# A change to a kernel

A Trainium2 kernel in raw Bass. Each change is traced through the code before it is run; then its result is given, and at the end why.

## The inputs

The reference program's inputs, by name, type and shape:

~~~text
x: float32 [8, 256, 256]
ctx_1024: float32 [8, 120, 256]
mask_BxSxS2_bk1: bool [8, 256, 120]
L0_xattn_Wq: float32 [256, 1024]
L0_xattn_bq: float32 [1024]
L0_xattn_Wk: float32 [256, 1024]
L0_xattn_bk: float32 [1024]
L0_xattn_Wv: float32 [256, 1024]
L0_xattn_bv: float32 [1024]
L0_xattn_Wo: float32 [1024, 256]
L0_xattn_bo: float32 [256]
L0_ffn_Wg: float32 [256, 8]
L0_ffn_W1: float32 [8, 256, 1024]
L0_ffn_b1: float32 [8, 1024]
L0_ffn_W2: float32 [8, 1024, 256]
L0_ffn_b2: float32 [8, 256]
L0_ffn_Ws1: float32 [256, 1024]
L0_ffn_bs1: float32 [1024]
L0_ffn_Ws2: float32 [1024, 256]
L0_ffn_bs2: float32 [256]
~~~

## The kernel

This version passes the check below. Parts that the changes do not touch are left out, as marked.

~~~python
import concourse.bass as bass
from concourse import mybir
from contextlib import ExitStack
F32 = mybir.dt.float32
F32R = mybir.dt.float32r
BF16 = mybir.dt.bfloat16
I32 = mybir.dt.int32
U32 = mybir.dt.uint32
U8 = mybir.dt.uint8
ALU = mybir.AluOpType
ACT = mybir.ActivationFunctionType
AX = mybir.AxisListType
def xattn_moe_kernel(nc, x, ctx_in, mask, wq, bq, wk, bk, wv, bv, wo, bo,
                     wg, w1, b1, w2, b2, ws1, bs1, ws2, bs2, out):
    B, S, C = x.shape
    SK = ctx_in.shape[1]
    HD = wq.shape[1]
    D = 64
    P = 128
    KC = C // P
    PAIRS = HD // P
    TILES = B * S // P
    GB = 2
    G = B // GB
    GT = TILES // G
    QT = S // P
    GW = GT * P
    N = G * PAIRS
# ... lines 29 to 31 left out
    NE = wg.shape[1]
    F = w1.shape[2]
    NF = F // P
    TE = TILES * NE
    NBLK = 2 * TILES + NE - 1
    NOBODY = B * S
    ROW = C + 9
    MASKED = -1e30
    U = 4
    XU = 6
    WCOLS = KC * HD
    HALF = HD // 2
    NBIAS = 3 * PAIRS + NF + NE * NF
    es = ExitStack()
    with es:
        def sem(name):
            return es.enter_context(nc.semaphore(name))
        def sb(name, shape, dt, stack=es):
            return stack.enter_context(nc.sbuf_tensor(name, shape, dt))
# ... lines 51 to 57 stand in the diff
        wq_lo, wq_hi = sb("wq_lo", [P, WCOLS], F32R, w), sb("wq_hi", [P, WCOLS], F32R, w)
        wo_lo, wo_hi = sb("wo_lo", [P, WCOLS], F32R, w), sb("wo_hi", [P, WCOLS], F32R, w)
        w.close()
        wv_raw, _wv = sb("wv_raw", [P, WCOLS], F32), sb("wv_rest", [P, WCOLS], F32)
        wk_raw, _wk = sb("wk_raw", [P, WCOLS], F32), sb("wk_rest", [P, WCOLS], F32)
        wq_raw, w1b1 = sb("wq_raw", [P, WCOLS], F32), sb("w1b1", [P, WCOLS], F32)
        wo_raw, w1b3 = sb("wo_raw", [P, WCOLS], F32), sb("w1b3", [P, WCOLS], F32)
        aT_hi = sb("aT_hi", [P, PAIRS, GW], F32R)
        aT_lo = sb("aT_lo", [P, PAIRS, GW], F32R)
        xT_hi = sb("xT_hi", [P, KC, GW], F32R)
        xT_lo = sb("xT_lo", [P, KC, GW], F32R)
        xg = sb("xg", [P, GT, C], F32)
        bias_t = sb("bias_t", [P, NBIAS], F32)
        brows = sb("brows", [NBIAS, P], F32)
        bo_bc = sb("bo_bc", [P, C], F32)
        bs2_bc = sb("bs2_bc", [P, C], F32)
        padrow = sb("padrow", [P, ROW], F32)
        startsi = sb("startsi", [P, NE], I32)
        ebi = sb("ebi", [P, 2, NBLK], I32)
        lg = sb("lg", [P, TILES, NE], F32)
# ... lines 78 to 86 left out
        epst = sb("epst", [P, GT], F32)
        nmax = sb("nmax", [P, 2, 2, GT], F32)
        ssum = sb("ssum", [P, 2, 2, GT], F32)
        rsum = sb("rsum", [P, 2, 2, GT], F32)
        below = sb("below", [P, P], BF16)
        onesb = sb("onesb", [P, P], BF16)
# ... lines 93 to 98 stand in the diff
        zg_lo = sb("zg_lo", [P, G - 1, KC, GW], F32R, z)
        a = ExitStack()
        ctxb = sb("ctxb", [SK, GB, C], F32, a)
        masku = sb("masku", [P, GT, SK], U8, a)
        maskb = sb("maskb", [P, GT, SK], BF16, a)
        cT_hi = sb("cT_hi", [P, KC, GB * SK], F32R, a)
        cT_lo = sb("cT_lo", [P, KC, GB * SK], F32R, a)
        vals = sb("vals", [SK, GB, HD], F32, a)
        qh = sb("qh", [P, 2, GW], F32, a)
        kh = sb("kh", [P, 2, GB * SK], F32, a)
        pT = sb("pT", [SK, 2, GT, P], F32, a)
# ... lines 110 to 115 stand in the diff
        xsT = sb("xsT", [P, 2, KC, P], F32, zm)
        yb = sb("yb", [P, 2, C], F32, zm)
        yw = sb("yw", [P, 2, C], F32, zm)
# ... lines 119 to 125 stand in the diff
        assign = sb("assign", [P, NE, TILES], BF16, am)
        inc = sb("inc", [P, NE, TILES], F32, am)
        pos = sb("pos", [P, NE, TILES], F32, am)
        falling = sb("falling", [P, NE], F32, am)
        blockno = sb("blockno", [P, NBLK], F32, am)
        cnti = sb("cnti", [P, NE], I32, am)
        blocks = sb("blocks", [P, NE], F32, am)
        ends = sb("ends", [P, NE], F32, am)
        starts = sb("starts", [P, NE], F32, am)
        cmpb = sb("cmpb", [P, NBLK, NE - 1], F32, am)
        ebf = sb("ebf", [P, NBLK], F32, am)
        place = sb("place", [P, 2, TILES], I32, am)
        nop = sb("nop", [P, 1], F32, am)
        am.close()
        zm.close()
        ps = ExitStack()
# ... lines 142 to 145 left out
        bank_t = [pb("bank_t0"), pb("bank_t1")]
        ps.close()
        bank_d = [bank_q, bank_k, bank_t[0], bank_t[1]]
        bank_h, bank_x, bank_y = bank_s, bank_o, bank_m
        names = """pad padded ve brow_in b_t biased bo_in bq_s xg_in mask_in ctx_in w_hi w_lo w_lo_pool wg_in wg_s bs2_in bs2_s const zeros iot
# ... lines 151 to 157 stand in the diff
        xs_in = [sem(f"xs_in{i}") for i in range(XU)]
        x_v = x.rearrange("b (t p) c -> p (b t) c", p=P)
        m_v = mask.rearrange("b (t p) k -> p (b t) k", p=P)
        ctx_v = ctx_in.rearrange("b k c -> k b c")
        out_f = out.rearrange("b s c -> (b s) c")
        out_v = out.rearrange("b (t p) c -> p (b t) c", p=P)
        rows_v = lambda w: w.rearrange("(k p) n -> p k n", p=P)
        halves = lambda t, h: t[:, :].rearrange("p (k n) -> p k n", k=KC)[:, :, h * HALF:(h + 1) * HALF]
        PIECES = []
        for name, h in (("k", 0), ("q", 0), ("v", 0), ("v", 1), ("q", 1), ("k", 1)):
            src, homes = {"q": (wq, (wq_raw, wq_lo, wq_hi)), "k": (wk, (wk_raw, wk_lo, wk_hi)), "v": (wv, (wv_raw, wv_lo, wv_hi))}[name]
            PIECES.append((rows_v(src)[:, :, h * HALF:(h + 1) * HALF],) + tuple(halves(t, h) for t in homes))
        PIECES.append((rows_v(wo),) + tuple(t[:, :].rearrange("p (k n) -> p k n", n=C) for t in (wo_raw, wo_lo, wo_hi)))
# ... lines 171 to 176 stand in the diff
        b1_all = bias_t[:, 3 * PAIRS + NF:].rearrange("p (e f) -> p e f", e=NE)
        def x_banks(g):
            return bank_q, bank_k if g else bank_o
        def zT(lo, g):
            if g == G - 1:
                return xT_lo if lo else xT_hi
            return (zg_lo if lo else zg_hi)[:, g, :, :]
        def three(o, st, mo, first, last):
            nc.tensor.matmul(o, st(0), mo(0), start=first, stop=False)
            nc.tensor.matmul(o, st(0), mo(1), start=False, stop=False)
            return nc.tensor.matmul(o, st(1), mo(0), start=False, stop=last)
# ... lines 188 to 193 left out
        POOL_LO = NF + NF // 2
# ... lines 195 to 199 left out
        at_assign, at_exp = [], []
        with nc.Block() as block:
            @block.sync
            def _(sp):
                def load_piece(i):
# ... lines 205 to 211 stand in the diff
                sp.dma_start(xg[:, :, :], x_v[:, 0:GT, :]).then_inc(s["xg_in"], 16)
                sp.dma_start(ctxb[:, :, :], ctx_v[:, 0:GB, :]).then_inc(s["ctx_in"], 16)
                for i in range(2):
                    load_piece(i)
# ... lines 216 to 240 stand in the diff
                    e = sp.value_load(ebi[0:1, 0, i:i + 1], min_val=0, max_val=NE - 1)
                    sp.dma_start(w1_home[i], w1[bass.ds(e, 1), :, :].rearrange("a (k p) n -> p (a k) n", p=P)).then_inc(w1_in[i], 16)
                store(1)
                sp.wait_ge(s["hp"], 3 * NF)
                sp.dma_start(b2_bc[:, :, :], b2.rearrange("(a e) c -> a e c", a=1).broadcast_to([P, NE, C])).then_inc(s["b2in"], 16)
                store(2)
# ... lines 247 to 257 stand in the diff
            def _(pool):
                pool.dma_start(bo_bc[:, :], bo.rearrange("(a n) -> a n", a=1).broadcast_to([P, C])).then_inc(s["bo_in"], 16)
                pool.dma_start(bs2_bc[:, :], bs2.rearrange("(a n) -> a n", a=1).broadcast_to([P, C])).then_inc(s["bs2_in"], 16)
                def rsqrt(stat):
                    pool.wait_ge(s["dv_ag"], stat * GT + GT)
# ... lines 263 to 265 left out
                def add_row(dst, src, row, done):
                    nc.gpsimd.tensor_tensor(dst, src, row[:, :].rearrange("p (a c) -> p a c", a=1).broadcast_to([P, 2, C]),
                                            ALU.add).then_inc(s[done], 1)
                def add_bo(g, h):
                    add_row(xall[:, g * GT + 2 * h:g * GT + 2 * h + 2, :], xg[:, 2 * h:2 * h + 2, :], bo_bc, "xbo")
# ... lines 271 to 274 left out
                def piece_lo(i, part=slice(None)):
                    pool.wait_ge(s["w_hi"], i + 1 + (part.start or 0) // 2)
                    raw, low, high = (v[:, part, :] for v in PIECES[i][1:])
                    nc.gpsimd.tensor_tensor(low, raw, high.bitcast(F32), ALU.subtract).then_inc(s["w_lo_pool"], 1)
                def scale(n):
                    for h in range(2):
                        pool.wait_ge(s["rc"], 2 * n + h + 1)
# ... lines 282 to 287 stand in the diff
                    nc.gpsimd.tensor_tensor(low[:, q], raw[:, q], high[:, q].bitcast(F32), ALU.subtract).then_inc(s[name + "_lo"], 1)
                nc.gpsimd.memset(mhalf[:, :], -0.5).then_inc(s["zeros"], 1)
                nc.gpsimd.memset(epst[:, :], EPS).then_inc(s["zeros"], 1)
                nc.gpsimd.memset(ident[:, :], 0.0).then_inc(s["zeros"], 1)
                nc.gpsimd.memset(identb[:, :], 0.0).then_inc(s["zeros"], 1)
# ... lines 293 to 299 left out
                pool.wait_ge(s["xg_in"], 16)
# ... lines 301 to 305 left out
                nc.gpsimd.iota(iotas[:, NE:NE + TILES], pattern=[[P, TILES]], base=0, channel_multiplier=1).then_inc(s["iot"], 1)
                nc.gpsimd.iota(iotas[:, NE + TILES:], pattern=[[1, NBLK]], base=0, channel_multiplier=0).then_inc(s["iot"], 1)
# ... lines 308 to 310 left out
                nc.gpsimd.memset(padrow[:, :], 0.0).then_inc(s["pad"], 1)
# ... lines 312 to 315 left out
                pool.wait_ge(s["pad"], 1)
                nc.gpsimd.memset(padrow[:, C:C + 1].bitcast(I32), NOBODY).then_inc(s["pad"], 1)
                for n in range(N):
                    g, p = n // PAIRS, n % PAIRS
                    scale(n)
                    if n in (1, 4, 5, 6):
                        c = (1, 4, 5, 6).index(n)
                        piece_lo(6, slice(2 * c, 2 * c + 2))
# ... lines 324 to 327 left out
                    if g + 1 < G and p in (2, 3):
                        pool.wait_ge(s["xg_in"], 16 * (g + 2))
                        add_bo(g + 1, p - 2)
                    if g + 1 < G and p == 4:
                        rsqrt(ln1_stat(g + 1))
                    if g and p in ((5, 6) if g + 1 < G else (3, 4)):
# ... lines 334 to 339 stand in the diff
                def hidden_lo(n):
                    pool.wait_ge(s["h_hi"], n + 1)
                    nc.gpsimd.tensor_tensor(hT_lo[:, n % NF, :], sh[:, n % 2, :], hT_hi[:, n % NF, :].bitcast(F32),
                                            ALU.subtract).then_inc(s["h_lo_pool"], 1)
                hidden_lo(0)
# ... lines 345 to 349 left out
                pool.wait_ge(s["placed"], 1)
                pool.wait_ge(s["padded"], 16)
                for t in range(TILES):
                    for c in range(2):
                        nc.gpsimd.indirect_dma_start(
                            out=slots, out_offset=bass.IndirectOffsetOnAxis(ap=place[:, c, t:t + 1].bitcast(U32), axis=0),
                            in_=xrows[:, t, :], in_offset=None).then_inc(s["scat"], 16)
                nc.gpsimd.memset(nop[:, :], 0.0).then_inc(s["nopped"], 1)
                last_token = pool.to_reg(B * S - 1)
                pool.wait_ge(s["outst"], 16 * G)
                for i in range(NBLK):
                    pool.wait_ge(s["yw_s"], i + 1)
                    if i:
                        pool.wait_ge(s["added"], 16 * i)
                    pool.wait_ge(s["nopped"], i + 1)
                    nc.gpsimd.tensor_tensor(nop[:, :], nop[:, :], nop[:, :], ALU.add).then_inc(s["nopped"], 1)
                    nc.gpsimd.indirect_dma_start(
                        out=out_f, out_offset=bass.IndirectOffsetOnAxis(ap=xs[:, i % XU, C:C + 1].bitcast(U32), axis=0),
                        in_=yw[:, i % 2, :], in_offset=None, bounds_check=last_token, oob_is_err=False,
                        compute_op=ALU.add).then_inc(s["added"], 16)
                pool.wait_ge(s["added"], 16 * NBLK)
            @block.vector
            def _(dve):
# ... lines 373 to 380 left out
                def normalize(tile, done, stat, dst, tiles=range(GT)):
                    dve.wait_ge(s["dv_rs"], stat + 1)
                    for t in tiles:
                        nc.vector.tensor_scalar(dst(t), tile(t), mv[:, t, 0:1], rstd[:, t:t + 1],
                                                ALU.subtract, ALU.mult).then_inc(s[done], 1)
                def piece_lo(i):
                    dve.wait_ge(s["w_hi"], i + 1)
                    _, raw, low, high = PIECES[i]
                    nc.vector.tensor_tensor(low, raw, high.bitcast(F32), ALU.subtract).then_inc(s["w_lo"], 1)
                def add_mask(g):
                    if g:
                        dve.wait_ge(s["sc"], g * PAIRS)
                    dve.wait_ge(s["mask_in"], 16 * (g + 1))
                    nc.vector.tensor_scalar(maskb[:, :, :], masku[:, :, :],
                                            MASKED, None, ALU.mult).then_inc(s["mb"], 1)
                def x_turned(g):
                    for k in range(KC):
                        dve.wait_ge(s["xt_hi"], g * KC + k + 1)
                        nc.vector.tensor_tensor(xT_lo[:, k, :], x_banks(g)[k][:, :], xT_hi[:, k, :].bitcast(F32),
                                                ALU.subtract).then_inc(s["xt_lo"], 1)
                def c_turned(g):
                    dve.wait_ge(s["ct_hi"], g + 1)
                    nc.vector.tensor_tensor(cT_lo[:, :, :].rearrange("p k n -> p (k n)"), bank_m[:, 0:KC * GB * SK],
                                            cT_hi[:, :, :].bitcast(F32).rearrange("p k n -> p (k n)"),
                                            ALU.subtract).then_inc(s["ct_lo"], 1)
                def values(g, h):
                    dve.wait_ge(s["vp"], 4 * g + 2 * h + 2)
                    nc.vector.tensor_copy(vals[:, 1, h * 512:(h + 1) * 512], (bank_m if g else bank_o, bank_t[1])[h][0:SK, :]).then_inc(s["v_dve"], 1)
                def k_out(n):
# ... lines 410 to 412 left out
                    nc.vector.tensor_scalar(kh[:, n % 2, :], bank_k[:, 0:GB * SK], bqk[:, 1, n % PAIRS:n % PAIRS + 1], None,
# ... lines 414 to 422 left out
                def pt_out(n):
                    for h in range(2):
                        dve.wait_ge(s["tp"], 2 * n + h + 1)
                        if n:
                            dve.wait_ge(s["pv"], n)
                        nc.vector.tensor_copy(pT[:, h, :, :].rearrange("p t q -> p (t q)"), bank_t[h][0:SK, :]).then_inc(s["pt"], 1)
                def a_lo(n):
                    dve.wait_ge(s["a_hi"], n + 1)
                    p = n % PAIRS
                    nc.vector.scalar_tensor_tensor(out=aT_lo[:, p, :], in0=bank_o[:, :], scalar=bqk[:, 2, p:p + 1],
                                                   in1=aT_hi[:, p, :].bitcast(F32), op0=ALU.add, op1=ALU.subtract).then_inc(s["a_lo"], 1)
                def residual(g, h):
                    dve.wait_ge(s["wo_d"], 2 * g + h + 1)
                    dve.wait_ge(s["xbo"], 2 * g + 2)
# ... lines 437 to 439 left out
                def z_lo(g, k, bank):
                    dve.wait_ge(s["z_hi"], g * KC + k + 1)
                    nc.vector.tensor_tensor(zT(1, g)[:, k, :], bank[:, :], zT(0, g)[:, k, :].bitcast(F32), ALU.subtract).then_inc(s["z_lo"], 1)
# ... lines 443 to 448 left out
                dve.wait_ge(s["xg_in"], 16)
# ... lines 450 to 460 left out
                for n in range(N):
# ... lines 462 to 491 left out
                    if n == 1:
                        dve.wait_ge(s["wg_in"], 17)
                        nc.vector.tensor_tensor(wg_lo[:, :, :], wg_raw[:, :, :], wg_hi[:, :, :].bitcast(F32), ALU.subtract).then_inc(s["wg_s"], 1)
# ... lines 495 to 503 left out
                    if g + 1 < G and p == 3:
                        dve.wait_ge(s["xg_in"], 16 * (g + 2))
# ... lines 506 to 509 left out
                    if g + 1 < G and p == 5:
                        dve.wait_ge(s["xbo"], 2 * (g + 2))
# ... lines 512 to 519 left out
                def link(ins):
                    steps[0] += 1
                    ins.then_inc(s["rdve"], 1)
                    dve.wait_ge(s["rdve"], steps[0])
                def over(v, n):
                    return v.rearrange("p (t a) -> p t a", a=1).broadcast_to([P, v.shape[1], n])
                dve.wait_ge(s["pv"], N)
                dve.wait_ge(s["iot"], 8)
                link(nc.vector.tensor_copy(falling[:, :], iotas[:, 0:NE]))
                link(nc.vector.tensor_copy(xrows[:, :, C].bitcast(I32), iotas[:, NE:NE + TILES]))
                link(nc.vector.tensor_copy(blockno[:, :], iotas[:, NE + TILES:]))
# ... lines 531 to 541 left out
                link(nc.vector.tensor_tensor(rt["d"][:, :, :], lg[:, :, :], over(rm["m"][:, :], NE), ALU.subtract))
                at_exp.append(steps[0])
                dve.wait_ge(s["rexp"], 1)
                link(nc.vector.tensor_reduce(rm["sum"][:, :], rt["p"][:, :, :], AX.X, ALU.add))
                link(nc.vector.reciprocal(rm["rs"][:, :], rm["sum"][:, :]))
                link(nc.vector.tensor_tensor(rt["p"][:, :, :], rt["p"][:, :, :], over(rm["rs"][:, :], NE), ALU.mult))
                fall = falling[:, :].rearrange("p (a e) -> p a e", a=1).broadcast_to([P, TILES, NE])
# ... lines 549 to 564 left out
                link(nc.vector.tensor_tensor(rm["w2"][:, :], rm["m2"][:, :], rm["rden"][:, :], ALU.mult))
                link(nc.vector.tensor_tensor(rt["eq"][:, :, :], rt["oh1"][:, :, :], over(rm["w1"][:, :], NE), ALU.mult))
                link(nc.vector.tensor_tensor(rt["tmp"][:, :, :], rt["oh2"][:, :, :], over(rm["w2"][:, :], NE), ALU.mult))
                link(nc.vector.tensor_tensor(xrows[:, :, C + 1:C + 1 + NE], rt["eq"][:, :, :], rt["tmp"][:, :, :], ALU.add))
                dve.wait_ge(s["rpre"], 1)
                pre = bank_m[:, 0:TE].rearrange("p (e t) -> p e t", t=TILES)
                tot = bank_m[:, TE:2 * TE].rearrange("p (e t) -> p e t", t=TILES)
                flat1 = lambda v: v.rearrange("p e t -> p (e t)")
                link(nc.vector.tensor_tensor_scan(flat1(inc[:, :, :]), flat1(reset[:, :, :]), bank_m[:, TE:2 * TE], 0.0, ALU.mult, ALU.add))
                link(nc.vector.tensor_scalar(cnti[:, :], inc[:, :, TILES - 1], float(P - 1), None, ALU.add))
# ... lines 575 to 577 left out
                link(nc.vector.tensor_tensor(starts[:, :], ends[:, :], blocks[:, :], ALU.subtract))
                link(nc.vector.tensor_tensor(pos[:, :, :], inc[:, :, :], tot, ALU.subtract))
                link(nc.vector.tensor_tensor(pos[:, :, :], pos[:, :, :], pre, ALU.add))
                link(nc.vector.scalar_tensor_tensor(out=pos[:, :, :], in0=over(starts[:, :], TILES), scalar=float(P),
# ... lines 582 to 587 left out
                nc.vector.tensor_copy(startsi[:, :], starts[:, :]).then_inc(s["placed"], 1)
                link(nc.vector.tensor_tensor(cmpb[:, :, :], over(blockno[:, :], NE - 1),
                                             starts[:, 1:NE].rearrange("p (a e) -> p a e", a=1).broadcast_to([P, NBLK, NE - 1]), ALU.is_ge))
                link(nc.vector.tensor_reduce(ebf[:, :], cmpb[:, :, :], AX.X, ALU.add))
                link(nc.vector.tensor_copy(ebi[:, 0, :], ebf[:, :]))
                dve.wait_ge(s["placed"], 1)
                nc.vector.tensor_scalar(ebi[:, 1, :], ebi[:, 0, :], 1, None, ALU.bitwise_and).then_inc(s["ebready"], 1)
                def shared_sum(g):
                    for t in range(GT):
                        dve.wait_ge(s["yp"], GT * g + t + 1)
# ... lines 598 to 600 left out
                        nc.vector.scalar_tensor_tensor(out=xa, in0=bank_d[t][:, 0:C], scalar=SHARED, in1=xa,
                                                       op0=ALU.mult, op1=ALU.add).then_inc(s["ysum"], 1)
                for g in range(G):
                    for f in range(NF):
                        n = g * NF + f
                        if n >= POOL_LO:
                            dve.wait_ge(s["h_hi"], n + 1)
                            nc.vector.tensor_tensor(hT_lo[:, f, :], sh[:, n % 2, :], hT_hi[:, f, :].bitcast(F32),
                                                    ALU.subtract).then_inc(s["h_lo_dve"], 1)
                        if g and f == (3 if g == 1 else 1):
                            shared_sum(g - 1)
                shared_sum(G - 1)
# ... lines 613 to 623 stand in the diff
                                            ALU.add).then_inc(s["yadd"], 1)
                    if i >= 2:
                        dve.wait_ge(s["added"], 16 * (i - 1))
                    dve.wait_ge(s["yadd"], i + 1)
# ... lines 628 to 634 stand in the diff
                row = 0
                for v in (bq, bk, bv, bs1):
                    r = v.rearrange("(a p) -> a p", p=P)
                    act.dma_start(brows[row:row + r.shape[0], :], r).then_inc(s["brow_in"], 16)
                    row += r.shape[0]
                act.dma_start(brows[row:, :], b1.rearrange("e (f p) -> (e f) p", p=P)).then_inc(s["brow_in"], 16)
                act.dma_start(wg_raw[:, :, :], wg.rearrange("(k p) n -> p k n", p=P)).then_inc(s["wg_in"], 16)
                def piece_hi(i, part=slice(None)):
                    act.wait_ge(wraw_in[i], 16)
                    nc.scalar.activation(PIECES[i][3][:, part, :], PIECES[i][1][:, part, :], ACT.Copy).then_inc(s["w_hi"], 1)
                def x_turned(g):
                    for k in range(KC):
                        act.wait_ge(s["xt"], g * KC + k + 1)
                        nc.scalar.activation(xT_hi[:, k, :], x_banks(g)[k][:, :], ACT.Copy).then_inc(s["xt_hi"], 1)
                def c_turned(g):
                    act.wait_ge(s["ct"], g + 1)
                    nc.scalar.activation(cT_hi[:, :, :], bank_m[:, 0:KC * GB * SK], ACT.Copy).then_inc(s["ct_hi"], 1)
                def values(g, h):
                    act.wait_ge(s["vp"], 4 * g + 2 * h + 1)
                    nc.scalar.activation(vals[:, 0, h * 512:(h + 1) * 512], (bank_m, bank_t[0])[h][0:SK, :], ACT.Copy).then_inc(s["v_act"], 1)
# ... lines 655 to 660 left out
                def exps(n):
                    for h in range(2):
# ... lines 663 to 665 left out
                        for t in range(GT):
                            st = (slice(None), n % 2, h, slice(t, t + 1))
                            last = nc.scalar.activation(pr[:, n % 2, h, t, :], bank_s[h][:, t * SK:(t + 1) * SK], ACT.Exp,
                                                        bias=nmax[st], accum_out=ssum[st])
                        last.then_inc(s["ex"], 1)
                def a_hi(n):
                    act.wait_ge(s["pv"], n + 1)
# ... lines 673 to 678 stand in the diff
                    nc.scalar.activation(lg[:, g * GT:(g + 1) * GT, :], bank_m[:, 0:GT * NE], ACT.Copy).then_inc(s["lgc"], 1)
                def shared_hi(name, raw, high, c):
                    act.wait_ge(s[name + "_in"], 16)
                    q = slice(c * 512, (c + 1) * 512)
                    nc.scalar.activation(high[:, q], raw[:, q], ACT.Copy).then_inc(s[name + "_hi"], 1)
# ... lines 684 to 688 left out
                nc.scalar.activation(bias_t[:, :], bank_s[1][:, 0:NBIAS], ACT.Copy).then_inc(s["biased"], 1)
# ... lines 690 to 693 left out
                for n in range(N):
# ... lines 695 to 707 left out
                    if n == 0:
# ... lines 709 to 712 left out
                        nc.scalar.activation(wg_hi[:, :, :], wg_raw[:, :, :], ACT.Copy).then_inc(s["wg_in"], 1)
                    if n in (1, 4, 5, 6):
                        c = (1, 4, 5, 6).index(n)
                        piece_hi(6, slice(2 * c, 2 * c + 2))
# ... lines 717 to 723 left out
                    if g + 1 == G and 2 <= p < 6:
                        shared_hi("ws1", wv_raw, wv_hi, p - 2)
                a_hi(N - 2)
                logits_out(G - 2)
                a_hi(N - 1)
                for c in range(4):
                    shared_hi("ws2", wk_raw, wk_hi, c)
                for n in range(G * NF):
                    f = n % NF
# ... lines 733 to 737 left out
                    nc.scalar.activation(hT_hi[:, f, :], sh[:, n % 2, :], ACT.Copy).then_inc(s["h_hi"], 1)
# ... lines 739 to 741 left out
                    if n == NF - 1:
                        act.wait_ge(s["rdve"], at_exp[0])
                        nc.scalar.activation(rt["p"][:, :, :], rt["d"][:, :, :], ACT.Exp).then_inc(s["rexp"], 1)
                act.wait_ge(s["ebready"], 1)
                def load(i):
                    if i >= XU:
                        act.wait_ge(s["added"], 16 * (i - XU + 1))
                    act.dma_start(xs[:, i % XU, :], slots[i * P:(i + 1) * P, :]).then_inc(xs_in[i % XU], 16)
                    e = act.value_load(ebi[0:1, 0, i:i + 1], min_val=0, max_val=NE - 1)
                    act.dma_start(w1_home[i % U], w1[bass.ds(e, 1), :, :].rearrange("a (k p) n -> p (a k) n", p=P)).then_inc(w1_in[i % U], 16)
                def silu(i):
                    act.wait_ge(s["b1_c"], i + 1)
                    for h in range(2):
                        act.wait_ge(s["g1"], 2 * i + h + 1)
                        for c in range(NF // 2):
                            f = h * NF // 2 + c
# ... lines 758 to 763 stand in the diff
                rows_t(0)
                silu(0)
                rows_t(1)
                for i in range(NBLK):
                    if i + 1 < NBLK:
                        silu(i + 1)
                    if i + 2 < NBLK:
                        rows_t(i + 2)
                    if i + 3 < NBLK:
                        load(i + 3)
            @block.tensor
            def _(pe):
                def turn_rows(g):
# ... lines 777 to 780 left out
                    for k in range(KC):
                        for t in range(GT):
                            src = xg[:, t, k * P:(k + 1) * P] if g else xrows[:, t, k * P:(k + 1) * P]
                            last = nc.tensor.transpose(x_banks(g)[k][:, t * P:(t + 1) * P], src, ident[:, :])
                        last.then_inc(s["xt"], 1)
                def turn_context(g):
                    pe.wait_ge(s["ctx_in"], 16 * (g + 1))
                    if g >= 2:
                        pe.wait_ge(s["lgc"], g - 1)
                    for k in range(KC):
                        for b in range(GB):
                            o = (k * GB + b) * SK
                            last = nc.tensor.transpose(bank_m[:, o:o + SK], ctxb[:, b, k * P:(k + 1) * P], ident[0:SK, 0:SK])
                    last.then_inc(s["ct"], 1)
# ... lines 795 to 797 left out
                def project_values(g, h, b):
# ... lines 799 to 804 left out
                    for k in range(KC):
                        last = three((bank_m if g or b == 0 else bank_o, bank_t[b])[h][0:SK, :],
                                     lambda lo: (cT_lo if lo else cT_hi)[:, k, b * SK:(b + 1) * SK],
                                     lambda lo: cols(wv_lo if lo else wv_hi, HD)[:, k, h * 512:(h + 1) * 512], k == 0, k == KC - 1)
                    last.then_inc(s["vp"], 1)
                def query(n):
# ... lines 811 to 817 left out
                    for k in range(KC):
                        if p == 0:
                            pe.wait_ge(s["xt_lo"], g * KC + k + 1)
                        last = three(bank_q[:, :], lambda lo: cols(wq_lo if lo else wq_hi, HD)[:, k, p * P:(p + 1) * P],
                                     lambda lo: (xT_lo if lo else xT_hi)[:, k, :], k == 0, k == KC - 1)
                    last.then_inc(s["qk_q"], 1)
                def key(n):
# ... lines 825 to 833 left out
                    for k in range(KC):
                        last = three(bank_k[:, 0:GB * SK], lambda lo: cols(wk_lo if lo else wk_hi, HD)[:, k, p * P:(p + 1) * P],
                                     lambda lo: (cT_lo if lo else cT_hi)[:, k, :], k == 0, k == KC - 1)
                    last.then_inc(s["qk_k"], 1)
# ... lines 838 to 840 left out
                def scores(n):
                    pe.wait_ge(s["q_s"], n + 1)
                    pe.wait_ge(s["k_s"], n + 1)
                    if n % PAIRS == 0:
                        pe.wait_ge(s["mb"], n // PAIRS + 1)
# ... lines 846 to 849 left out
                    for t in range(GT):
                        b = t // QT
                        for h in range(2):
                            r = slice(h * D, (h + 1) * D)
                            last = nc.tensor.matmul(bank_s[h][:, t * SK:(t + 1) * SK], qh[r, n % 2, t * P:(t + 1) * P],
                                                    kh[r, n % 2, b * SK:(b + 1) * SK], start=False, stop=t == GT - 1)
                    last.then_inc(s["sc"], 1)
                def transposes(n):
                    for h in range(2):
# ... lines 859 to 863 left out
                        for t in range(GT):
                            last = nc.tensor.transpose(bank_t[h][0:SK, t * P:(t + 1) * P], pr[:, n % 2, h, t, :], ident[:, :])
                        last.then_inc(s["tp"], 1)
                def attend(n):
# ... lines 868 to 876 left out
                    for b in range(GB):
                        for h in range(2):
                            c = (2 * p + h) * D
                            last = nc.tensor.matmul(bank_o[h * D:(h + 1) * D, b * S:(b + 1) * S], vals[:, b, c:c + D],
                                                    pT[:, h, b * QT:(b + 1) * QT, :], start=True, stop=True)
                    last.then_inc(s["pv"], 1)
                def project_out(g):
# ... lines 884 to 888 left out
                    for h in range(2):
                        for t in range(2):
                            for p in range(PAIRS):
# ... lines 892 to 894 left out
                                last = three((bank_m, bank_o)[h][:, t * C:(t + 1) * C], lambda lo: (aT_lo if lo else aT_hi)[:, p, q],
                                             lambda lo: cols(wo_lo if lo else wo_hi, C)[:, p, :], p == 0, p == PAIRS - 1)
                        last.then_inc(s["wo_d"], 1)
                def z_turn(g, k, bank):
# ... lines 899 to 901 left out
                    for t in range(GT):
                        last = nc.tensor.transpose(bank[:, t * P:(t + 1) * P], xrows[:, g * GT + t, k * P:(k + 1) * P], ident[:, :])
                    last.then_inc(s["ztp"], 1)
                def logits(g):
                    pe.wait_ge(s["z_lo"], g * KC + KC)
                    pe.wait_ge(s["wg_s"], 1)
                    for t in range(GT):
                        for k in range(KC):
                            last = three(bank_m[:, t * NE:(t + 1) * NE], lambda lo: zT(lo, g)[:, k, t * P:(t + 1) * P],
                                         lambda lo: (wg_lo if lo else wg_hi)[:, k, :], k == 0, k == KC - 1)
                    last.then_inc(s["lgt"], 1)
# ... lines 913 to 921 left out
                for n in range(N):
# ... lines 923 to 925 left out
                    if n == 0:
                        qk(1)
                        for h in range(2):
                            for b in range(GB):
# ... lines 930 to 950 left out
                    if p == 0 and g:
                        for b in range(GB):
# ... lines 953 to 955 left out
                transposes(N - 1)
                attend(N - 1)
                project_out(G - 1)
                def up(n):
                    g, f = n // NF, n % NF
                    if n >= 2:
                        pe.wait_ge(s["silu"], n - 1)
                    else:
                        pe.wait_ge(s["ex"], 2 * N)
                        pe.wait_ge(s["ws1_lo"], 4)
                    for k in range(KC):
                        last = three(bank_s[n % 2][:, :], lambda lo: cols(wv_lo if lo else wv_hi, F)[:, k, f * P:(f + 1) * P],
                                     lambda lo: zT(lo, g)[:, k, :], k == 0, k == KC - 1)
                    last.then_inc(s["hp"], 1)
                def down(g):
                    if g == 0:
                        pe.wait_ge(s["ws2_lo"], 4)
                        pe.wait_ge(s["z_lo"], G * KC)
                        pe.wait_ge(s["pt"], 2 * N)
                    for f in range(NF):
                        wait_h_lo(pe, g * NF + f)
                        for t in range(GT):
                            if g and f == 0:
                                pe.wait_ge(s["ysum"], GT * (g - 1) + t + 1)
                            last = three(bank_d[t][:, 0:C], lambda lo: (hT_lo if lo else hT_hi)[:, f, t * P:(t + 1) * P],
                                         lambda lo: cols(wk_lo if lo else wk_hi, C)[:, f, :], f == 0, f == NF - 1)
                            if f == NF - 1:
                                last.then_inc(s["yp"], 1)
                def prefix():
                    pe.wait_ge(s["iot"], 8)
                    pe.wait_ge(s["rdve"], at_assign[0])
                    a_ = assign[:, :, :].rearrange("p e t -> p (e t)")
                    nc.tensor.matmul(bank_m[:, 0:TE], below[:, :], a_, start=True, stop=True)
                    nc.tensor.matmul(bank_m[:, TE:2 * TE], onesb[:, :], a_, start=True, stop=True).then_inc(s["rpre"], 1)
                for n in range(G * NF):
# ... lines 991 to 994 left out
                    if n == 5:
                        pe.wait_ge(s["x2"], 2 * G)
                        logits(G - 1)
                    if n == NF + 1:
                        prefix()
# ... lines 1000 to 1006 stand in the diff
                        pe.wait_ge(s["xsT_c"], i)
                    for k in range(KC):
                        last = nc.tensor.transpose(bank_x[:, k * P:(k + 1) * P], xs[:, i % XU, k * P:(k + 1) * P], ident[:, :])
                    last.then_inc(s["xsT_p"], 1)
                def expert_up(i):
                    pe.wait_ge(w1_in[i % U], 16 * (i // U + 1))
                    pe.wait_ge(s["xsT_c"], i + 1)
                    for h in range(2):
                        if i:
                            pe.wait_ge(s["hsilu"], 2 * i)
                        else:
                            pe.wait_ge(s["silu"], G * NF)
                        for c in range(NF // 2):
                            f = h * NF // 2 + c
                            for k in range(KC):
                                last = nc.tensor.matmul(bank_h[h][:, c * P:(c + 1) * P], w1_home[i % U][:, k, f * P:(f + 1) * P],
                                                        xsT[:, i % 2, k, :], start=k == 0, stop=k == KC - 1)
                        last.then_inc(s["g1"], 1)
# ... lines 1025 to 1039 stand in the diff
                rows_t(1)
                for i in range(NBLK):
                    if i + 1 < NBLK:
                        expert_up(i + 1)
                    if i + 2 < NBLK:
                        rows_t(i + 2)
# ... lines 1046 to 1048 left out
def kernel(**inputs):
# ... lines 1050 to 1055 left out
    for name in _INS:
        a = _np.ascontiguousarray(inputs[name])
        arrays[f"in_{name}"] = a
        args.append(nc.dram_tensor(f"in_{name}", a.shape, _mybir.dt.from_np(a.dtype), kind="ExternalInput").ap())
    shape = inputs['x'].shape
    out = nc.dram_tensor("out_dram", shape, _mybir.dt.float32, kind="ExternalOutput").ap()
# ... lines 1062 to 1064 left out
~~~

## The check

Each version is built for the chip and then run in the instruction-level simulator with its race detector on. The run must end, and the outputs must be finite and agree with the reference within bounds. A version can fail by a data race, a semaphore race, a deadlock, NaN or inf, wrong values, a read of memory that it has not written, or a refusal by the build. The simulator fills memory that was never written with NaN and refuses most reads of bytes that still belong to an earlier tile. The race detector takes semaphore waits and drains, with what follows from them, as order. Queue order serves between TensorE's matmuls and transposes, except in the row-tile case below; on another engine it does not order a compute instruction's write after an earlier compute instruction's read, whatever the distance. It also counts as data races, when nothing orders them, two engines on one PSUM bank and 32-partition quadrant, reads included; two matmuls from different row tiles of one tiling mode into one bank and quadrant; and two Pool instructions in which different Q7 cores both read or both write the same 16 partitions, the cores being counted from each operand's start partition. A wait on an engine's compute instruction covers its earlier compute instructions. Most reads of SBUF or PSUM bytes last written under another tensor's name are refused, padding included.

## Change 1, to the kernel above

~~~diff
--- before.py
+++ after.py
@@ -51,7 +51,12 @@
         ident = sb("ident", [P, P], F32)
         identb = sb("identb", [P, P], BF16)
         xall = sb("xall", [P, TILES, C], F32)
-        xrows = sb("xrows", [P, TILES, ROW], F32)
+        r = ExitStack()
+        xrows = sb("xrows", [P, TILES, ROW], F32, r)
+        r.close()
+        hh_hi = sb("hh_hi", [P, 2, NF, P], F32R)
+        hh_lo = sb("hh_lo", [P, 2, NF, P], F32R)
+        _xr = sb("xrows_rest", [P, TILES * ROW - 4 * NF * P], F32)
         w = ExitStack()
         wv_lo, wv_hi = sb("wv_lo", [P, WCOLS], F32R, w), sb("wv_hi", [P, WCOLS], F32R, w)
         wk_lo, wk_hi = sb("wk_lo", [P, WCOLS], F32R, w), sb("wk_hi", [P, WCOLS], F32R, w)
@@ -93,6 +98,11 @@
         iotas = sb("iotas", [P, NE + TILES + NBLK], I32)
         ones8 = sb("ones8", [P, NE], F32)
         reset = sb("reset", [P, NE, TILES], F32)
+        CW = 512
+        NPIECES = NE * NF * C // CW
+        W2_AT = [{0: 0, 1: 0, 4: 0, 5: 0, 6: 0, 12: 2, 20: 2, 26: 2}.get(n, 0 if n > 27 else 2 if n % PAIRS in (0, 7) else 1) for n in range(N)]
+        assert sum(W2_AT) == NPIECES
+        w2s = nc.dram_tensor("w2s", (2 * NE * P, NF * C), F32, kind="Internal").ap()
         slots = nc.dram_tensor("slots", (NBLK * P, ROW), F32, kind="Internal").ap()
         z = ExitStack()
         zg_hi = sb("zg_hi", [P, G - 1, KC, GW], F32R, z)
@@ -110,6 +120,10 @@
         pr = sb("pr", [P, 2, 2, GT, SK], F32, a)
         a.close()
         z.close()
+        zs = ExitStack()
+        zs_front = sb("zs_front", [P, (2 * (G - 1) - 1) * KC * GW], F32, zs)
+        praw = sb("praw", [P, 2, CW], F32, zs)
+        zs.close()
         zm = ExitStack()
         hbT = sb("hbT", [P, 2, NF, P], F32, zm)
         b2_bc = sb("b2_bc", [P, NE, C], F32, zm)
@@ -119,7 +133,6 @@
         b1_col = sb("b1_col", [P, 2, NF], F32, zm)
         zrest = sb("zrest", [P, 2 * (G - 1) * KC * GW - 2 * NF * P - NE * C - 2 * KC * P - 4 * C - 2 * NF], F32, zm)
         am = ExitStack()
-        we2 = sb("we2", [P, 2, NF, C], F32, am)
         xs = sb("xs", [P, XU, ROW], F32, am)
         rt = {n: sb("rt_" + n, [P, TILES, NE], F32, am) for n in ("d", "p", "eq", "oh1", "oh2", "p2", "tmp")}
         rm = {n: sb("rm_" + n, [P, TILES], F32, am) for n in ("m", "sum", "rs", "m1", "t1", "m2", "t2", "den", "rden", "w1", "w2", "p1", "p2")}
@@ -151,7 +164,7 @@
                    ln1 xbo xt ct xt_hi xt_lo ct_hi ct_lo vp v_act v_dve mb qk_q qk_k q_s k_s
                    sc mx ex rc nrm tp pt pv a_hi a_lo wo_d x2 ln2 dv_st dv_ag dv_rs
                    ztp z_hi z_lo lgt lgc xb2 ws1_in ws2_in ws1_hi ws1_lo ws2_hi ws2_lo hp silu h_hi h_lo_pool h_lo_dve yp ysum outst
-                   rexp rdve rpre scat placed ebready b2in we_in we_ready xsT_p xsT_c g1 b1_c hsilu g2 yadd yw_s added nopped""".split()
+                   rexp rdve rpre scat placed ebready b2in we_in we_ready xsT_p xsT_c g1 b1_c hsilu hh_hi_s hh_lo_s p_in p_hi p_lo p_hi_out p_lo_out g2 yadd yw_s added nopped""".split()
         s = {n: sem(n) for n in names}
         wraw_in = [sem(f"wraw_in{i}") for i in range(7)]
         w1_in = [sem(f"w1_in{i}") for i in range(U)]
@@ -171,6 +184,10 @@
         cols = lambda t, n: t[:, :].rearrange("p (k n) -> p k n", n=n)
         w1_home = [t[:, :].rearrange("p (k f) -> p k f", k=KC) for t in (wq_raw, w1b1, wo_raw, w1b3)]
         hT_hi, hT_lo = aT_hi, aT_lo
+        w2_hi, w2_lo = (v[:, :, :].rearrange("p a n -> p (a n)").rearrange("p (r f c) -> p r f c", r=2, f=NF) for v in (aT_hi, aT_lo))
+        ph, pl = zg_hi[:, G - 2, :, :], zg_lo[:, G - 2, :, :]
+        NP = NF * C // CW
+        w2_cols = lambda half, c: w2s[(half * NE + c // NP) * P:(half * NE + c // NP + 1) * P, c % NP * CW:(c % NP + 1) * CW]
         sh = xg[:, :, :].rearrange("p t c -> p (t c)").rearrange("p (r n) -> p r n", r=2)
         bqk = bias_t[:, 0:3 * PAIRS].rearrange("p (i a) -> p i a", i=3)
         bs1c = bias_t[:, 3 * PAIRS:3 * PAIRS + NF]
@@ -205,7 +222,20 @@
                     src, raw, _, _ = PIECES[i]
                     sp.dma_start(raw, src).then_inc(wraw_in[i], 16)
                 def load_expert(e):
-                    sp.dma_start(we2[:, e % 2, :, :], w2[e].rearrange("(k p) n -> p k n", p=P)).then_inc(s["we_in"], 16)
+                    for half, home in enumerate((w2_hi, w2_lo)):
+                        sp.dma_start(home[:, e % 2, :, :].bitcast(F32), w2s[(half * NE + e) * P:(half * NE + e + 1) * P, :]
+                                     .rearrange("p (f c) -> p f c", f=NF)).then_inc(s["we_in"], 16)
+                def load_raw(c):
+                    if c >= 2:
+                        sp.wait_ge(s["p_lo_out"], 16 * (c - 1))
+                    q = CW // C * (c % NP)
+                    sp.dma_start(praw[:, c % 2, :].rearrange("p (k n) -> p k n", n=C),
+                                 w2[c // NP].rearrange("(k p) n -> p k n", p=P)[:, q:q + CW // C, :]).then_inc(s["p_in"], 16)
+                def store_halves(c):
+                    sp.wait_ge(s["p_hi"], c + 1)
+                    sp.dma_start(w2_cols(0, c), ph[:, c % 2, :].bitcast(F32)).then_inc(s["p_hi_out"], 16)
+                    sp.wait_ge(s["p_lo"], c + 1)
+                    sp.dma_start(w2_cols(1, c), pl[:, c % 2, :].bitcast(F32)).then_inc(s["p_lo_out"], 16)
                 def store(g):
                     sp.wait_ge(s["ysum"], GT * (g + 1))
                     sp.dma_start(out_v[:, g * GT:(g + 1) * GT, :], xall[:, g * GT:(g + 1) * GT, :]).then_inc(s["outst"], 16)
@@ -216,25 +246,30 @@
                 sp.dma_start(masku[:, :, :], m_v[:, 0:GT, :]).then_inc(s["mask_in"], 16)
                 for i in range(2, 7):
                     load_piece(i)
-                for g in range(1, G):
-                    sp.wait_ge(s["mb"], g)
-                    sp.dma_start(masku[:, :, :], m_v[:, g * GT:(g + 1) * GT, :]).then_inc(s["mask_in"], 16)
-                    sp.wait_ge(s["xt"], g * KC)
-                    sp.wait_ge(s["xbo"], 2 * g)
-                    sp.dma_start(xg[:, :, :], x_v[:, g * GT:(g + 1) * GT, :]).then_inc(s["xg_in"], 16)
-                    sp.wait_ge(s["ct"], g)
-                    sp.dma_start(ctxb[:, :, :], ctx_v[:, g * GB:(g + 1) * GB, :]).then_inc(s["ctx_in"], 16)
-                    if g == 1:
-                        sp.wait_ge(s["pad"], 2)
-                        sp.dma_start(slots.rearrange("(b p) n -> p b n", p=P), padrow[:, :].rearrange("p (a n) -> p a n", a=1)
-                                     .broadcast_to([P, NBLK, ROW])).then_inc(s["padded"], 16)
+                for c in range(2):
+                    load_raw(c)
+                for n in range(N):
+                    for c in range(sum(W2_AT[:n]), sum(W2_AT[:n + 1])):
+                        store_halves(c)
+                        if c + 2 < NPIECES:
+                            load_raw(c + 2)
+                    g = (n + 1) // PAIRS
+                    if n % PAIRS == PAIRS - 1 and g < G:
+                        sp.wait_ge(s["mb"], g)
+                        sp.dma_start(masku[:, :, :], m_v[:, g * GT:(g + 1) * GT, :]).then_inc(s["mask_in"], 16)
+                        sp.wait_ge(s["xt"], g * KC)
+                        sp.wait_ge(s["xbo"], 2 * g)
+                        sp.dma_start(xg[:, :, :], x_v[:, g * GT:(g + 1) * GT, :]).then_inc(s["xg_in"], 16)
+                        sp.wait_ge(s["ct"], g)
+                        sp.dma_start(ctxb[:, :, :], ctx_v[:, g * GB:(g + 1) * GB, :]).then_inc(s["ctx_in"], 16)
+                        if g == 1:
+                            sp.wait_ge(s["pad"], 2)
+                            sp.dma_start(slots.rearrange("(b p) n -> p b n", p=P), padrow[:, :].rearrange("p (a n) -> p a n", a=1)
+                                         .broadcast_to([P, NBLK, ROW])).then_inc(s["padded"], 16)
                 sp.wait_ge(s["vp"], 4 * G)
                 sp.dma_start(cols(wv_raw, F), rows_v(ws1)).then_inc(s["ws1_in"], 16)
                 sp.wait_ge(s["qk_k"], N)
                 sp.dma_start(cols(wk_raw, C), rows_v(ws2)).then_inc(s["ws2_in"], 16)
-                sp.wait_ge(s["pv"], N)
-                for e in range(2):
-                    load_expert(e)
                 store(0)
                 sp.wait_ge(s["ebready"], 1)
                 for i in range(3):
@@ -247,11 +282,17 @@
                 sp.wait_ge(s["scat"], 2 * TILES * 16)
                 for i in range(3):
                     sp.dma_start(xs[:, i, :], slots[i * P:(i + 1) * P, :]).then_inc(xs_in[i], 16)
+                sp.wait_ge(s["yp"], G * GT)
+                sp.wait_ge(s["p_hi_out"], 16 * NPIECES)
+                sp.wait_ge(s["p_lo_out"], 16 * NPIECES)
+                for e in range(2):
+                    load_expert(e)
                 store(3)
-                for e in range(2, NE):
-                    sp.wait_ge(s["g2"], 1 + sp.value_load(startsi[0:1, e - 1:e], min_val=0, max_val=NBLK))
-                    load_expert(e)
-                    sp.wait_ge(s["we_in"], 16 * (e + 1))
+                for e in range(NE):
+                    if e >= 2:
+                        sp.wait_ge(s["g2"], 1 + sp.value_load(startsi[0:1, e - 1:e], min_val=0, max_val=NBLK))
+                        load_expert(e)
+                    sp.wait_ge(s["we_in"], 32 * (e + 1))
                     sp.sem_inc(s["we_ready"], 1)
                 sp.wait_ge(s["outst"], 16 * G)
             @block.gpsimd
@@ -282,6 +323,13 @@
                         pt = pr[:, n % 2, h, :, :]
                         nc.gpsimd.tensor_tensor(pt, pt, rsum[:, n % 2, h, :].rearrange("p (t a) -> p t a", a=1).broadcast_to([P, GT, SK]),
                                                 ALU.mult).then_inc(s["nrm"], 1)
+                def split_piece(c):
+                    pool.wait_ge(s["p_in"], 16 * (c + 1))
+                    if c >= 2:
+                        pool.wait_ge(s["p_hi_out"], 16 * (c - 1))
+                    nc.gpsimd.tensor_copy(ph[:, c % 2, :], praw[:, c % 2, :]).then_inc(s["p_hi"], 1)
+                    pool.wait_ge(s["p_hi"], c + 1)
+                    nc.gpsimd.tensor_tensor(pl[:, c % 2, :], praw[:, c % 2, :], ph[:, c % 2, :].bitcast(F32), ALU.subtract).then_inc(s["p_lo"], 1)
                 def shared_lo(name, raw, low, high, c):
                     pool.wait_ge(s[name + "_hi"], c + 1)
                     q = slice(c * 512, (c + 1) * 512)
@@ -334,6 +382,8 @@
                         add_bs2(g - 1, p - (5 if g + 1 < G else 3))
                     if g + 1 == G and 2 <= p < 6:
                         shared_lo("ws1", wv_raw, wv_lo, wv_hi, p - 2)
+                    for c in range(sum(W2_AT[:n]), sum(W2_AT[:n + 1])):
+                        split_piece(c)
                 for c in range(4):
                     shared_lo("ws2", wk_raw, wk_lo, wk_hi, c)
                 rsqrt(ln2_stat(G - 1))
@@ -613,11 +663,20 @@
                 def bias(i):
                     e = dve.value_load(ebi[0:1, 0, i:i + 1], min_val=0, max_val=NE - 1)
                     nc.vector.tensor_copy(b1_col[:, i % 2, :], b1_all[:, bass.ds(e, 1), :].rearrange("p a f -> p (a f)")).then_inc(s["b1_c"], 1)
+                def inner_lo(i):
+                    for h in range(2):
+                        q = slice(h * NF // 2, (h + 1) * NF // 2)
+                        dve.wait_ge(s["hh_hi_s"], 2 * i + h + 1)
+                        nc.vector.tensor_tensor(hh_lo[:, i % 2, q, :], hbT[:, i % 2, q, :], hh_hi[:, i % 2, q, :].bitcast(F32),
+                                                ALU.subtract).then_inc(s["hh_lo_s"], 1)
                 dve.wait_ge(s["ebready"], 1)
                 bias(0)
                 bias(1)
+                inner_lo(0)
                 dve.wait_ge(s["b2in"], 16)
                 for i in range(NBLK):
+                    if i + 1 < NBLK:
+                        inner_lo(i + 1)
                     e = dve.value_load(ebi[0:1, 0, i:i + 1], min_val=0, max_val=NE - 1)
                     dve.wait_ge(s["g2"], i + 1)
                     nc.vector.tensor_tensor(yb[:, i % 2, :], bank_y[:, 0:C], b2_bc[:, bass.ds(e, 1), :].rearrange("p a c -> p (a c)"),
@@ -628,7 +687,6 @@
                     nc.vector.tensor_scalar(yw[:, i % 2, :], yb[:, i % 2, :], xs[:, i % XU, bass.ds(e + (C + 1), 1)], None,
                                             ALU.mult).then_inc(s["yw_s"], 1)
                     if i + 2 < NBLK:
-                        dve.wait_ge(s["hsilu"], 2 * (i + 1))
                         bias(i + 2)
             @block.scalar
             def _(act):
@@ -673,6 +731,9 @@
                     nc.scalar.activation(aT_hi[:, n % PAIRS, :], bank_o[:, :], ACT.Identity, bias=bqk[:, 2, n % PAIRS:n % PAIRS + 1]).then_inc(s["a_hi"], 1)
                 def z_hi(g, k, bank):
                     act.wait_ge(s["ztp"], g * KC + k + 1)
+                    if g == G - 2:
+                        act.wait_ge(s["p_hi_out"], 16 * NPIECES)
+                        act.wait_ge(s["p_lo_out"], 16 * NPIECES)
                     nc.scalar.activation(zT(0, g)[:, k, :], bank[:, :], ACT.Copy).then_inc(s["z_hi"], 1)
                 def logits_out(g):
                     act.wait_ge(s["lgt"], g + 1)
@@ -758,6 +819,9 @@
                             last = nc.scalar.activation(hbT[:, i % 2, f, :], bank_h[h][:, c * P:(c + 1) * P], ACT.Silu,
                                                         bias=b1_col[:, i % 2, f:f + 1])
                         last.then_inc(s["hsilu"], 1)
+                        act.wait_ge(s["hsilu"], 2 * i + h + 1)
+                        q = slice(h * NF // 2, (h + 1) * NF // 2)
+                        nc.scalar.activation(hh_hi[:, i % 2, q, :], hbT[:, i % 2, q, :], ACT.Copy).then_inc(s["hh_hi_s"], 1)
                 def rows_t(i):
                     act.wait_ge(s["xsT_p"], i + 1)
                     nc.scalar.activation(xsT[:, i % 2, :, :], bank_x[:, 0:KC * P], ACT.Copy).then_inc(s["xsT_c"], 1)
@@ -1000,7 +1064,6 @@
                     if n % NF == NF - 1:
                         down(n // NF)
                 pe.wait_ge(s["ebready"], 1)
-                pe.sem_inc(s["we_ready"], 2)
                 def rows_t(i):
                     pe.wait_ge(xs_in[i % XU], 16 * (i // XU + 1))
                     if i:
@@ -1025,15 +1088,13 @@
                 def expert_down(i):
                     e = pe.value_load(ebi[0:1, 0, i:i + 1], min_val=0, max_val=NE - 1)
                     slot = pe.value_load(ebi[0:1, 1, i:i + 1], min_val=0, max_val=1)
-                    pe.wait_ge(s["hsilu"], 2 * (i + 1))
-                    if i == 0:
-                        pe.wait_ge(s["we_in"], 32)
+                    pe.wait_ge(s["hh_lo_s"], 2 * (i + 1))
                     pe.wait_ge(s["we_ready"], e + 1)
                     if i:
                         pe.wait_ge(s["yadd"], i)
                     for f in range(NF):
-                        last = nc.tensor.matmul(bank_y[:, 0:C], hbT[:, i % 2, f, :], we2[:, bass.ds(slot, 1), f, :].rearrange("p a c -> p (a c)"),
-                                                start=f == 0, stop=f == NF - 1)
+                        last = three(bank_y[:, 0:C], lambda lo: (hh_lo if lo else hh_hi)[:, i % 2, f, :],
+                                     lambda lo: (w2_lo if lo else w2_hi)[:, bass.ds(slot, 1), f, :].rearrange("p a c -> p (a c)"), f == 0, f == NF - 1)
                     last.then_inc(s["g2"], 1)
                 rows_t(0)
                 expert_up(0)
~~~

### Trace

1. Hunks in order.
- SBUF: `xrows` is released, and `hh_hi`, `hh_lo` and `_xr` take its place.
- Constants: `CW`, `NPIECES`, `W2_AT` and the DRAM tensor `w2s`.
- `zs_front` and `praw` are laid over the z region. `we2` is removed.
- Semaphores added: `hh_hi_s hh_lo_s p_in p_hi p_lo p_hi_out p_lo_out`.
- Views: `w2_hi/w2_lo` on `aT_hi/aT_lo`; `ph/pl` on `zg_hi/zg_lo[:, G-2]`; `w2_cols`.
- SP: new `load_expert`, `load_raw` and `store_halves`. The loop over groups becomes a loop over `n`. The expert loads move after `yp`, and the `we_in` counts change.
- Pool: `split_piece`, called at the end of each trip of `n`.
- DVE: `inner_lo`; the `hsilu` wait before `bias(i + 2)` goes.
- ACT: waits in `z_hi`, and an `hh_hi` copy in `silu`.
- PE: `we_ready` +2 goes, and `expert_down` uses `three`.

2. Sizes.
- `bank_t` has two entries and `bank_d` four, indexed by `t` in `range(GT)`. `x_banks(g)[k]` has two. `store(3)` is the last store.
- These point to GT=4, KC=2, C=256, GW=512, PAIRS=8, G=4, N=32 and NF=8.
- `W2_AT` by group: n=0..7 gives 0,0,1,1,0,0,0,2 = 4. n=8..15 gives 2,1,1,1,2,1,1,2 = 11. n=16..23 also gives 11. n=24..31 gives 2,1,2,1,0,0,0,0 = 6.
- The sum is 32 = NE·8·256/512 with NE=8, so the assertion holds.

3. Does the `xrows` overlay fit? `xrows` holds 16·265 = 4240 floats. `hh_hi` and `hh_lo` take 2048 each, and `_xr` takes 144, so the total matches. The first `hh_hi` write in `silu(0)` follows `g1`, then `xs_in`, then SP's `sp.wait_ge(s["scat"], 2 * TILES * 16)`. The scatter reads of `xrows` are therefore finished.

4. Does `praw` collide with `pl`? `zs_front` is 5·1024 = 5120 floats, so `praw` covers 5120..6143. `zg_lo[:, 2]` starts at 3072+2048 = 5120, so they are the same bytes. The subtraction is elementwise in place. `praw` is refilled only after `sp.wait_ge(s["p_lo_out"], 16 * (c - 1))`, which covers the store of that half. The overlay is consistent.

5. What order does the new SP loop impose?
- After the weight pieces, `load_raw(0)` and `load_raw(1)` are issued.
- Trips n=0 and n=1 have `W2_AT` 0 and n%8 is not 7, so SP does nothing.
- Trip n=2: `sum(W2_AT[:2])` = 0 and `sum(W2_AT[:3])` = 1, so c=0. SP runs `store_halves(0)`, whose first line is `sp.wait_ge(s["p_hi"], c + 1)`, that is `p_hi` ≥ 1.
- Only at n=7, by `if n % PAIRS == PAIRS - 1 and g < G:` with g=1, does SP reach `sp.dma_start(xg[:, :, :], x_v[:, g * GT:(g + 1) * GT, :])`, which takes `xg_in` from 16 to 32.
- SP's stream is sequential, so nothing after the wait at n=2 is issued until `p_hi` reaches 1.

6. Who raises `p_hi`? Only `split_piece(c)` on Pool: `nc.gpsimd.tensor_copy(ph[:, c % 2, :], ...).then_inc(s["p_hi"], 1)`. Piece 0 falls in Pool's trip n=2, in the loop at the end of the trip body.

7. What stands before it in Pool's trip n=2? There g=0 and p=2, so `if g + 1 < G and p in (2, 3):` holds and `pool.wait_ge(s["xg_in"], 16 * (g + 2))` asks for 32. The initial `xg` load supplies 16. The other 16 come from SP's g=1 load at its n=7.
- Pool therefore waits for `xg_in` = 32 before it can split piece 0.
- SP waits for piece 0 before it can issue the load that makes `xg_in` 32.

8. Does another line break the cycle?
- In the old code the g=1 loads came directly after the weight pieces, behind `mb` ≥ 1, `xt` ≥ KC and `xbo` ≥ 2, none of which needs Pool's trip n=2.
- The new order puts two piece stores of trips 2 and 3, and two of trip 7, in front of the same load.
- The printed `xg_in` counts are 16 per group: DVE too waits `16 * (g + 2)` at p == 3. A second supplier would have to stand in a left-out line, and the printed counts leave no place for one.
- DVE also stops, at n=3 on the same `xg_in` ≥ 32. PE and ACT stop after it, since `nrm` and later products stop coming.

9. Can piece 0 be reached by another route? Pool issues from one stream, and the wait precedes `split_piece` in it. Attaching the work to a different engine is not what the code does. The cycle does not depend on timing: SP blocks at n=2 and Pool blocks at n=2 on every schedule.

10. Remaining places: partial counts. `load_raw(0)` and `load_raw(1)` both raise `p_in`, and Pool would wait for 16. Similarly `sp.wait_ge(s["we_in"], 32 * (e + 1))` at e=0 stands with four loads (64) in flight. The Trainium skill's DMA page says that two DMAs in flight on one semaphore can fill each other's count, and that completion is not FIFO per issuing engine. These are suspect, but Pool's first `p_in` wait stands behind the blocked `xg_in` wait, and the `we_in` wait is far later in SP's stream. Neither is reached.

11. `z_hi` for g=2 waits for 512 on both output counts before it overwrites `ph` (`zg_hi[:, 2]`). `z_lo` follows it through `z_hi`, so `pl` is covered. `load_expert` follows `yp` ≥ 16, so `aT_hi/aT_lo` are no longer read as `hT`. Dropping `hsilu` before `bias(i + 2)` is covered: DVE's `inner_lo(i + 1)` waits for `hh_hi_s`, which follows the silu of that block.

12. `am` without `we2` places `xs`, `rt` and `rm` lower over the attention buffers. DVE's writes come after `dve.wait_ge(s["pv"], N)`, and `xs` is loaded after `scat`, so no new conflict appears there.

13. Ranking. The SP/Pool cycle at n=2 (`p_hi` ≥ 1 against `xg_in` ≥ 32) is certain and comes before the first use of any suspect semaphore count. The shared DMA counts rank second, as possible semaphore races later on. The forecast is that the run stops with SP and Pool waiting on each other.

Verdict before the run: it deadlocks (chance of passing: 3 in 100).

### Result

The version deadlocked.

~~~text
DeadlockException: Deadlock detected!
simulate(): machine quiescent with 27 timeline(s) still parked — deadlock:
  core 0 I-1277: parked on SemWait { wait: SyncWait { sync_type: semaphore, id: 108, ant_name: Some("xg_in"), wait_mode: sem_ge_imm, wait_value: Some(32), wait_reg: None }, receive_overhead_ns: 7 }
  core 0 I-4136: parked on SemWait { wait: SyncWait { sync_type: semaphore, id: 138, ant_name: Some("mx"), wait_mode: sem_ge_imm, wait_value: Some(9), wait_reg: None }, receive_overhead_ns: 8 }
  core 0 I-501: parked on SemWait { wait: SyncWait { sync_type: semaphore, id: 108, ant_name: Some("xg_in"), wait_mode: sem_ge_imm, wait_value: Some(32), wait_reg: None }, receive_overhead_ns: 35 }
[cut]
~~~

## Trying a fix

Steps 5 to 8 found it: I-1277 and I-501 wait for `xg_in` 32, I-4136 for `mx` 9; the rest is cut. Loads must precede the pieces that need them; `ws1` repeats the slip at n=26. Step 10's shared counts are mended too.

~~~diff
--- before.py
+++ after.py
@@ -165,5 +165,5 @@
                    sc mx ex rc nrm tp pt pv a_hi a_lo wo_d x2 ln2 dv_st dv_ag dv_rs
                    ztp z_hi z_lo lgt lgc xb2 ws1_in ws2_in ws1_hi ws1_lo ws2_hi ws2_lo hp silu h_hi h_lo_pool h_lo_dve yp ysum outst
-                   rexp rdve rpre scat placed ebready b2in we_in we_ready xsT_p xsT_c g1 b1_c hsilu hh_hi_s hh_lo_s p_in p_hi p_lo p_hi_out p_lo_out g2 yadd yw_s added nopped""".split()
+                   rexp rdve rpre scat placed ebready b2in we_in we_ready xsT_p xsT_c g1 b1_c hsilu hh_hi_s hh_lo_s p_in0 p_in1 p_hi p_lo p_hi_out p_lo_out g2 yadd yw_s added nopped""".split()
         s = {n: sem(n) for n in names}
         wraw_in = [sem(f"wraw_in{i}") for i in range(7)]
@@ -228,8 +228,9 @@
                 def load_raw(c):
                     if c >= 2:
+                        sp.wait_ge(s["p_hi_out"], 16 * (c - 1))
                         sp.wait_ge(s["p_lo_out"], 16 * (c - 1))
                     q = CW // C * (c % NP)
                     sp.dma_start(praw[:, c % 2, :].rearrange("p (k n) -> p k n", n=C),
-                                 w2[c // NP].rearrange("(k p) n -> p k n", p=P)[:, q:q + CW // C, :]).then_inc(s["p_in"], 16)
+                                 w2[c // NP].rearrange("(k p) n -> p k n", p=P)[:, q:q + CW // C, :]).then_inc(s[f"p_in{c % 2}"], 16)
                 def store_halves(c):
                     sp.wait_ge(s["p_hi"], c + 1)
@@ -254,6 +255,6 @@
                         if c + 2 < NPIECES:
                             load_raw(c + 2)
-                    g = (n + 1) // PAIRS
-                    if n % PAIRS == PAIRS - 1 and g < G:
+                    g = n // PAIRS + 1
+                    if n % PAIRS == 1 and g < G:
                         sp.wait_ge(s["mb"], g)
                         sp.dma_start(masku[:, :, :], m_v[:, g * GT:(g + 1) * GT, :]).then_inc(s["mask_in"], 16)
@@ -267,6 +268,7 @@
                             sp.dma_start(slots.rearrange("(b p) n -> p b n", p=P), padrow[:, :].rearrange("p (a n) -> p a n", a=1)
                                          .broadcast_to([P, NBLK, ROW])).then_inc(s["padded"], 16)
-                sp.wait_ge(s["vp"], 4 * G)
-                sp.dma_start(cols(wv_raw, F), rows_v(ws1)).then_inc(s["ws1_in"], 16)
+                    if n % PAIRS == 1 and g == G:
+                        sp.wait_ge(s["vp"], 4 * G)
+                        sp.dma_start(cols(wv_raw, F), rows_v(ws1)).then_inc(s["ws1_in"], 16)
                 sp.wait_ge(s["qk_k"], N)
                 sp.dma_start(cols(wk_raw, C), rows_v(ws2)).then_inc(s["ws2_in"], 16)
@@ -293,5 +295,5 @@
                         sp.wait_ge(s["g2"], 1 + sp.value_load(startsi[0:1, e - 1:e], min_val=0, max_val=NBLK))
                         load_expert(e)
-                    sp.wait_ge(s["we_in"], 32 * (e + 1))
+                    sp.wait_ge(s["we_in"], 32 * max(2, e + 1))
                     sp.sem_inc(s["we_ready"], 1)
                 sp.wait_ge(s["outst"], 16 * G)
@@ -325,5 +327,5 @@
                                                 ALU.mult).then_inc(s["nrm"], 1)
                 def split_piece(c):
-                    pool.wait_ge(s["p_in"], 16 * (c + 1))
+                    pool.wait_ge(s[f"p_in{c % 2}"], 16 * (c // 2 + 1))
                     if c >= 2:
                         pool.wait_ge(s["p_hi_out"], 16 * (c - 1))
~~~

Group loads now leave SP after trips 1, 9 and 17, before Pool needs `xg_in` at 2, 10 and 18; `ws1` leaves after trip 25. Split slots, the `p_hi_out` wait and `we_in` 64 leave no count open to a later DMA. The main risk is the left-out place of `z_hi` for group 2: before trip 27's exponentials it would likely close another cycle. Chance of passing: 77 in 100.

The patched version passed the check.

The run confirms that both cycles are gone; it was not made on a chip. Moving the loads cures the fault and keeps the w2 split. The split `p_in`, the `p_hi_out` wait and the `we_in` change were not tested alone. A `praw` refill also waits for the high store, and expert 0 for expert 1's loads. The fear about `z_hi`, resting on left-out lines, did not come true.

## Why change 1 failed

The deciding rule comes from the code: each engine's stream stops at its wait, so a load queued behind a wait for another engine's work cannot feed that work. The kernel before the change had no piece waits before its group and ws1 loads. A chip hangs too; the Trainium skill's page on debugging hangs names unsatisfiable semaphore waits as a cause.

The trace in hindsight. The forecast was right. Steps 5 to 7 decided it, and they hold. Recounted: 4 + 11 + 11 + 6 = 32 pieces; 4240 − 4096 = 144; 5 · 1024 = 5120; 16 · 32 = 512. Step 2 infers its shapes; step 12 rests partly on uses of those buffers in left-out lines. Step 8's claim that no left-out line supplies `xg_in` is borne out.

The trace missed the ws1 cycle, since it stopped at the first one. Step 10's doubt about the shared `p_in` and `we_in` stays untested: the deadlock came before those waits, and the patched version no longer waits on either count in that way.

To carry over. When waits for another engine's work are put ahead of existing loads on one issuing engine, list what that other engine waits for, directly or through further engines, before it does the work, and check that none of it is a load now queued behind those waits, for every group and the last weights too.
